# A change to a kernel

A Trainium2 kernel in Tile for eight cores. Each change is traced through the code before it is run; then its result is given, and at the end why.

## The reference

~~~python
import numpy as np
import jax
import jax.numpy as jnp
def _softmax(x, axis=-1):
    return jax.nn.softmax(x, axis=axis)
def _gelu(x):
    return jax.nn.gelu(x, approximate=True)
def _silu(x):
    return jax.nn.silu(x)
def _sigmoid(x):
    return jax.nn.sigmoid(x)
def _layernorm(x, axis=-1, eps=1e-05):
    m = jnp.mean(x, axis=axis, keepdims=True)
    v = jnp.var(x, axis=axis, keepdims=True)
    return (x - m) / jnp.sqrt(v + eps)
def _scatter_add(tgt, idx, src, axis=0):
    return tgt.at[idx].add(src)
def _segment_sum(src, seg, n):
    return jax.ops.segment_sum(src, seg, n)
kernel_name = 'mk_rec_standalone_d1_rec_r8_607844'
def setup_float32(seed: int=0):
    np.random.seed(seed)
    _w = jnp.asarray
    def _rec_inputs():
        import jax
        import jax.numpy as jnp
        _rk = jax.random.key(0)
        r_feature_emb = -0.000292821 + 1.00034 * jax.random.normal(jax.random.fold_in(_rk, 1), (2048, 32, 64), jnp.float32)
        return r_feature_emb
    r_feature_emb = _rec_inputs()
    def _L0_rec_setup():
        import jax, jax.numpy as jnp
        import numpy as np
        NUM_FIELDS = 32
        EMBED_DIM = 64
        INTERACT_DIM = NUM_FIELDS * (NUM_FIELDS - 1) // 2
        key = jax.random.key(0)
        k1, k2 = jax.random.split(key)
        feature_emb = jax.random.normal(k1, (256, NUM_FIELDS, EMBED_DIM), dtype=jnp.float32)
        std = float(np.sqrt(2.0 / (EMBED_DIM + EMBED_DIM)))
        bilinear_W = jax.random.normal(k2, (INTERACT_DIM, EMBED_DIM, EMBED_DIM), dtype=jnp.float32) * std
        return {'feature_emb': feature_emb, 'bilinear_W': bilinear_W}
    _L0_rec_all = _L0_rec_setup()
    _L0_rec_in = {k: v for k, v in _L0_rec_all.items() if k in ('bilinear_W',)}
    del _L0_rec_all
    return {'r_feature_emb': r_feature_emb, 'L0_rec_bilinear_W': _L0_rec_in['bilinear_W']}
def reference_float32(r_feature_emb, L0_rec_bilinear_W):
    import jax
    import jax.numpy as jnp
    def _L0_rec_ref(feature_emb, bilinear_W):
        import jax, jax.numpy as jnp
        import numpy as np
        NUM_FIELDS = 32
        EMBED_DIM = 64
        INTERACT_DIM = NUM_FIELDS * (NUM_FIELDS - 1) // 2
        nf = feature_emb.shape[1]
        i_idx, j_idx = jnp.triu_indices(nf, k=1)
        v_i = feature_emb[:, i_idx, :]
        v_j = feature_emb[:, j_idx, :]
        proj = jnp.einsum('bpd,pde->bpe', v_i, bilinear_W)
        return proj * v_j
    y = _L0_rec_ref(r_feature_emb, L0_rec_bilinear_W)
    return y
_drawn_inputs = setup_float32
def setup_float32(seed=0):
    import zlib
    import numpy as np
    out = dict(_drawn_inputs(seed))
    spreads = {}
    factors = {}
    for name, (base, spread) in spreads.items():
        noise = np.random.default_rng([zlib.crc32(name.encode()), seed]).standard_normal(out[name].shape)
        drawn = base * np.exp(spread * noise) if base else spread * noise
        out[name] = jnp.asarray(drawn.astype(out[name].dtype))
    for name, factor in factors.items():
        out[name] = (out[name] * factor).astype(out[name].dtype)
    return out
def setup_inputs():
    return {k: jnp.asarray(v).astype(jnp.bfloat16) for k, v in setup_float32(0).items()}
def reference(**inputs):
    out = reference_float32(**{k: v.astype(jnp.float32) for k, v in inputs.items()})
    return jax.tree.map(lambda v: v.astype(jnp.bfloat16), out)
~~~

## The kernel

This version passes the check below.

~~~python
from concourse import mybir
from concourse.libnrt import PhysicalAddress, get_dma_mask_from_physical, logical_to_physical_core_id
from concourse.masks import make_identity
NF, D = 32, 64
NP = NF * (NF - 1) // 2
OFF = [sum(NF - 1 - k for k in range(i)) for i in range(NF)]
T = 2
RP = 16
NB = 3
BF = mybir.dt.bfloat16
F32 = mybir.dt.float32
def input_shard_spec():
    return {"r_feature_emb": (("core_a", "core_b", "hbm"), None, None)}
def lowest(mask, n):
    got = 0
    for b in range(16):
        if mask >> b & 1 and got.bit_count() < n:
            got |= 1 << b
    assert got.bit_count() == n
    return got
def segments(p0, p1):
    segs = []
    for i in range(NF - 1):
        a, b = max(p0, OFF[i]), min(p1, OFF[i] + NF - 1 - i)
        if a < b:
            segs.append((i, i + 1 + a - OFF[i], a, b))
    return segs
def kernel(tc, ins, outs):
    nc = tc.nc
    x, w, out = ins["r_feature_emb"], ins["L0_rec_bilinear_W"], outs[0]
    wcol = {}
    ncol = [0, 0]
    for i in range(NF - 1):
        wcol[i] = ncol[i % 2]
        ncol[i % 2] += NF - 1 - i
    with (
        tc.sbuf_pool(name="const", bufs=1) as const,
        tc.sbuf_pool(name="mine", bufs=3) as minep,
        tc.psum_pool(name="ps", bufs=3) as ps,
        tc.psum_pool(name="pst", bufs=2) as pst,
    ):
        ident = const.tile([128, 128], BF, name="ident")
        make_identity(nc, ident[:])
        v = const.tile([128, T, NF, D], BF, name="v")
        vt = const.tile([128, T, NF // 2, 128], BF, name="vt")
        wt = const.tile([128, max(ncol), D], BF, name="wt")
        recv = [const.tile([128, 7, T, RP * D], BF, name=f"recv{k}") for k in range(NB)]
        for t in range(T):
            nc.scalar.dma_start(out=v[:, t], in_=x[t * 128:(t + 1) * 128])
        for i in range(NF - 1):
            n, h = NF - 1 - i, 64 * (i % 2)
            nc.scalar.dma_start(
                out=wt[h:h + 64, wcol[i]:wcol[i] + n, :],
                in_=w[OFF[i]:OFF[i] + n].rearrange("p d e -> d p e"),
            )
        for t in range(T):
            for g in range(4):
                pt = pst.tile([128, 4, 128], BF, name="pt")
                for q in range(4):
                    f = 2 * (4 * g + q)
                    nc.tensor.transpose(pt[:, q], v[:, t, f:f + 2, :].rearrange("p f d -> p (f d)"), ident[:])
                nc.scalar.copy(out=vt[:, t, 4 * g:4 * g + 4], in_=pt[:])
        with tc.collective(
            replica_groups=[list(range(8))], sems=2 * NB, shared_outs=[r[:] for r in recv]
        ) as cc:
            recv_sem, credit = cc.sems[:NB], cc.sems[NB:]
            for r in range(NP // RP):
                p0, k = r * RP, r % NB
                m = minep.tile([128, T, RP * D], BF, name="m")
                for t in range(T):
                    for i, j, a, b in segments(p0, p0 + RP):
                        n = b - a
                        h = 64 * (i % 2)
                        acc = ps.tile([128, RP * D], F32, name="acc")
                        for c in range(0, n, 8):
                            e = min(n, c + 8)
                            wc = wcol[i] + a - OFF[i]
                            nc.tensor.matmul(
                                acc[:, c * D:e * D],
                                lhsT=vt[h:h + 64, t, i // 2],
                                rhs=wt[h:h + 64, wc + c:wc + e, :].rearrange("p q e -> p (q e)"),
                                start=True, stop=True,
                            )
                        nc.vector.tensor_mul(
                            m[:, t, (a - p0) * D:(b - p0) * D],
                            acc[:, :n * D],
                            v[:, t, j:j + n, :].rearrange("p f d -> p (f d)"),
                        )
                for arm in tc.SwitchCoreId([mybir.EngineType.Pool, mybir.EngineType.SP], n=128):
                    rank, base = arm.logical % 8, arm.logical - arm.logical % 8
                    if rank == 0:
                        if r >= NB:
                            for s in range(1, 8):
                                pa = PhysicalAddress.from_phys(logical_to_physical_core_id(base + s, arm.node_id_4))
                                mask = get_dma_mask_from_physical(arm.pa.phys, pa.phys)
                                cc.remote_sem_update(
                                    credit[k], pid=pa.pnc, routing_id=pa.rid,
                                    dma_engine_mask=lowest(mask, 1), release=[recv[k][:]],
                                )
                        nc.sync.dma_start(
                            out=out[0:256, p0:p0 + RP, :].rearrange("(t p) q e -> p t (q e)", p=128),
                            in_=m[:],
                        )
                        cc.wait_inc(recv_sem[k], 8 * 7, acquire=[recv[k][:]])
                        nc.sync.dma_start(
                            out=out[256:2048, p0:p0 + RP, :].rearrange("(s p) q e -> p s (q e)", p=128),
                            in_=recv[k][:].rearrange("p s t f -> p (s t) f"),
                        )
                    else:
                        pa = PhysicalAddress.from_phys(logical_to_physical_core_id(base, arm.node_id_4))
                        mask = get_dma_mask_from_physical(arm.pa.phys, pa.phys)
                        if r >= NB:
                            cc.wait_inc(credit[k], 1, block_collective=True)
                        cc.remote_dma(
                            recv[k][:, rank - 1], m[:], remote_sem=recv_sem[k],
                            pid=pa.pnc, routing_id=pa.rid, dma_engine_mask=lowest(mask, 8),
                        )
~~~

## The check

Each version is built for the chip and then run in the instruction-level simulator with its race detector on. The run must end, and the outputs must be finite and agree with the reference within bounds. A version can fail by a data race, a semaphore race, a deadlock, NaN or inf, wrong values, a read of memory that it has not written, or a refusal by the build. The simulator fills memory that was never written with NaN and refuses most reads of bytes that still belong to an earlier tile. Tile gives a tile its slot at its first write; tiles of one tag take their slots in the order in which the code first writes them, while other ready work may be reordered; a deadlock over slots is found when the kernel is built. The race detector takes semaphore waits and drains, with what follows from them, as order. Queue order serves between TensorE's matmuls and transposes, except in the row-tile case below; on another engine it does not order a compute instruction's write after an earlier compute instruction's read, whatever the distance. It also counts as data races, when nothing orders them, two engines on one PSUM bank and 32-partition quadrant, reads included; two matmuls from different row tiles of one tiling mode into one bank and quadrant; and two Pool instructions in which different Q7 cores both read or both write the same 16 partitions, the cores being counted from each operand's start partition. A wait on an engine's compute instruction covers its earlier compute instructions. Most reads of SBUF or PSUM bytes last written under another tensor's name are refused, padding included.

## Change 1, to the kernel above

~~~diff
--- before.py
+++ after.py
@@ -2,11 +2,16 @@
 from concourse.libnrt import PhysicalAddress, get_dma_mask_from_physical, logical_to_physical_core_id
 from concourse.masks import make_identity
 NF, D = 32, 64
+OFF = [sum(NF - 1 - k for k in range(i)) for i in range(NF)]
 NP = NF * (NF - 1) // 2
-OFF = [sum(NF - 1 - k for k in range(i)) for i in range(NF)]
+NQ = NF // 2
 T = 2
-RP = 16
-NB = 3
+RP = 8
+NB = 8
+ROUNDS = [4, 4] + [8] * 61
+SEPARATE = 6
+AHEAD = 6
+SIGNAL = 2
 BF = mybir.dt.bfloat16
 F32 = mybir.dt.float32
 def input_shard_spec():
@@ -28,90 +33,108 @@
 def kernel(tc, ins, outs):
     nc = tc.nc
     x, w, out = ins["r_feature_emb"], ins["L0_rec_bilinear_W"], outs[0]
-    wcol = {}
-    ncol = [0, 0]
-    for i in range(NF - 1):
-        wcol[i] = ncol[i % 2]
-        ncol[i % 2] += NF - 1 - i
+    start = [sum(ROUNDS[:r]) for r in range(len(ROUNDS))]
+    assert sum(ROUNDS) == NP
+    wbase = [sum(NF - 1 - 2 * k for k in range(q)) for q in range(NQ)]
+    first = [max(r for r in range(len(ROUNDS)) if start[r] <= OFF[2 * q]) for q in range(NQ)]
+    def wload(eng, i):
+        n, h, c = NF - 1 - i, 64 * (i % 2), wbase[i // 2]
+        return eng.dma_start(
+            out=wt[h:h + 64, c:c + n, :], in_=w[OFF[i]:OFF[i] + n].rearrange("p d e -> d p e")
+        )
     with (
         tc.sbuf_pool(name="const", bufs=1) as const,
-        tc.sbuf_pool(name="mine", bufs=3) as minep,
-        tc.psum_pool(name="ps", bufs=3) as ps,
+        tc.psum_pool(name="ps", bufs=5) as ps,
         tc.psum_pool(name="pst", bufs=2) as pst,
     ):
         ident = const.tile([128, 128], BF, name="ident")
+        v = const.tile([128, T, NF, D], BF, name="v")
+        vt = const.tile([128, NQ, T, 128], BF, name="vt")
+        wt = const.tile([128, NQ * NQ, D], BF, name="wt")
+        recv = [const.tile([128, 8 * T * RP * D], BF, name=f"recv{k}") for k in range(NB)]
         make_identity(nc, ident[:])
-        v = const.tile([128, T, NF, D], BF, name="v")
-        vt = const.tile([128, T, NF // 2, 128], BF, name="vt")
-        wt = const.tile([128, max(ncol), D], BF, name="wt")
-        recv = [const.tile([128, 7, T, RP * D], BF, name=f"recv{k}") for k in range(NB)]
-        for t in range(T):
-            nc.scalar.dma_start(out=v[:, t], in_=x[t * 128:(t + 1) * 128])
-        for i in range(NF - 1):
-            n, h = NF - 1 - i, 64 * (i % 2)
-            nc.scalar.dma_start(
-                out=wt[h:h + 64, wcol[i]:wcol[i] + n, :],
-                in_=w[OFF[i]:OFF[i] + n].rearrange("p d e -> d p e"),
-            )
-        for t in range(T):
-            for g in range(4):
-                pt = pst.tile([128, 4, 128], BF, name="pt")
-                for q in range(4):
-                    f = 2 * (4 * g + q)
-                    nc.tensor.transpose(pt[:, q], v[:, t, f:f + 2, :].rearrange("p f d -> p (f d)"), ident[:])
-                nc.scalar.copy(out=vt[:, t, 4 * g:4 * g + 4], in_=pt[:])
+        nc.sync.dma_start(out=v[:, 0], in_=x[0:128])
+        nc.sync.dma_start(out=v[:, 1], in_=x[128:256])
+        wload(nc.sync, 0)
+        wload(nc.sync, 1)
+        for q in range(NQ):
+            nc.gpsimd.memset(wt[64:128, wbase[q] + NF - 2 - 2 * q, :], 0.0)
+        warm = const.tile([128, 1], BF, name="warm")
+        nc.scalar.copy(out=warm[:], in_=ident[:, 0:1])
+        def transposes(q):
+            pt = pst.tile([128, T, 128], BF, name="pt")
+            for t in range(T):
+                nc.tensor.transpose(pt[:, t], v[:, t, 2 * q:2 * q + 2, :].rearrange("p f d -> p (f d)"), ident[:])
+            nc.scalar.copy(out=vt[:, q], in_=pt[:])
+        transposes(0)
+        muls = []
+        stores = []
+        sync = mybir.DependencyInfo(mybir.DependencyClass.Sync, mybir.DependencyReason.DATA)
         with tc.collective(
-            replica_groups=[list(range(8))], sems=2 * NB, shared_outs=[r[:] for r in recv]
+            replica_groups=[list(range(8))], sems=2 * NB + NQ - 1, shared_outs=[r[:] for r in recv] + [wt[:]]
         ) as cc:
-            recv_sem, credit = cc.sems[:NB], cc.sems[NB:]
-            for r in range(NP // RP):
-                p0, k = r * RP, r % NB
-                m = minep.tile([128, T, RP * D], BF, name="m")
+            recv_sem, credit, wsem = cc.sems[:NB], cc.sems[NB:2 * NB], [None] + cc.sems[2 * NB:]
+            for r, n in enumerate(ROUNDS):
+                p0, k = start[r], r % NB
+                slot = recv[k][:, :8 * T * n * D].rearrange("p (s t f) -> p s t f", s=8, t=T)
+                for q in range(1, NQ):
+                    if max(0, first[q] - 2) == r:
+                        transposes(q)
                 for t in range(T):
-                    for i, j, a, b in segments(p0, p0 + RP):
-                        n = b - a
-                        h = 64 * (i % 2)
+                    for i, j, a, b in segments(p0, p0 + n):
+                        h, c = 64 * (i % 2), wbase[i // 2] + a - OFF[i]
                         acc = ps.tile([128, RP * D], F32, name="acc")
-                        for c in range(0, n, 8):
-                            e = min(n, c + 8)
-                            wc = wcol[i] + a - OFF[i]
-                            nc.tensor.matmul(
-                                acc[:, c * D:e * D],
-                                lhsT=vt[h:h + 64, t, i // 2],
-                                rhs=wt[h:h + 64, wc + c:wc + e, :].rearrange("p q e -> p (q e)"),
-                                start=True, stop=True,
-                            )
-                        nc.vector.tensor_mul(
-                            m[:, t, (a - p0) * D:(b - p0) * D],
-                            acc[:, :n * D],
-                            v[:, t, j:j + n, :].rearrange("p f d -> p (f d)"),
+                        nc.tensor.matmul(
+                            acc[:, :(b - a) * D],
+                            lhsT=vt[h:h + 64, i // 2, t],
+                            rhs=wt[h:h + 64, c:c + b - a, :].rearrange("p q e -> p (q e)"),
+                            start=True, stop=True,
                         )
+                        mul = nc.vector.tensor_mul(
+                            slot[:, 0, t, (a - p0) * D:(b - p0) * D],
+                            acc[:, :(b - a) * D],
+                            v[:, t, j:j + b - a, :].rearrange("p f d -> p (f d)"),
+                        )
+                muls.append(mul)
+                loads = [q for q in range(1, NQ) if max(0, first[q] - AHEAD) == r]
+                sends = [q for q in range(1, NQ) if max(1, first[q] - AHEAD + 2) == r]
                 for arm in tc.SwitchCoreId([mybir.EngineType.Pool, mybir.EngineType.SP], n=128):
                     rank, base = arm.logical % 8, arm.logical - arm.logical % 8
                     if rank == 0:
                         if r >= NB:
-                            for s in range(1, 8):
-                                pa = PhysicalAddress.from_phys(logical_to_physical_core_id(base + s, arm.node_id_4))
-                                mask = get_dma_mask_from_physical(arm.pa.phys, pa.phys)
-                                cc.remote_sem_update(
-                                    credit[k], pid=pa.pnc, routing_id=pa.rid,
-                                    dma_engine_mask=lowest(mask, 1), release=[recv[k][:]],
-                                )
+                            signal = cc.remote_sem_update_broadcast(credit[k], release=[slot[:, 1:8]])
+                            assert signal.ins.remote_sem_inc() == 8 * SIGNAL
+                            cc.wait_inc(credit[k], SIGNAL, acquire_for_writing=[warm[:]])
+                        for q in sends:
+                            cc.wait_inc(wsem[q], 8, acquire=[wt[:, wbase[q]:wbase[q] + NF - 1 - 2 * q, :]])
+                        if r < SEPARATE:
+                            nc.sync.dma_start(
+                                out=out[0:256, p0:p0 + n, :].rearrange("(t p) q e -> p t (q e)", p=128),
+                                in_=slot[:, 0],
+                            )
+                        s = 1 if r < SEPARATE else 0
+                        cc.wait_inc(recv_sem[k], 8 * 7, acquire=[slot[:, 1:8]])
                         nc.sync.dma_start(
-                            out=out[0:256, p0:p0 + RP, :].rearrange("(t p) q e -> p t (q e)", p=128),
-                            in_=m[:],
-                        )
-                        cc.wait_inc(recv_sem[k], 8 * 7, acquire=[recv[k][:]])
-                        nc.sync.dma_start(
-                            out=out[256:2048, p0:p0 + RP, :].rearrange("(s p) q e -> p s (q e)", p=128),
-                            in_=recv[k][:].rearrange("p s t f -> p (s t) f"),
+                            out=out[256 * s:2048, p0:p0 + n, :].rearrange("(s p) q e -> p s (q e)", p=128),
+                            in_=slot[:, s:8].rearrange("p s t f -> p (s t) f"),
                         )
                     else:
                         pa = PhysicalAddress.from_phys(logical_to_physical_core_id(base, arm.node_id_4))
-                        mask = get_dma_mask_from_physical(arm.pa.phys, pa.phys)
+                        mask = lowest(get_dma_mask_from_physical(arm.pa.phys, pa.phys), 8)
+                        for q in loads:
+                            for i in (2 * q, 2 * q + 1):
+                                if i < NF - 1:
+                                    wload(nc.sync, i)
                         if r >= NB:
-                            cc.wait_inc(credit[k], 1, block_collective=True)
+                            cc.wait_inc(credit[k], SIGNAL, block_collective=True)
                         cc.remote_dma(
-                            recv[k][:, rank - 1], m[:], remote_sem=recv_sem[k],
-                            pid=pa.pnc, routing_id=pa.rid, dma_engine_mask=lowest(mask, 8),
+                            slot[:, rank], slot[:, 0], remote_sem=recv_sem[k],
+                            pid=pa.pnc, routing_id=pa.rid, dma_engine_mask=mask,
                         )
+                        for q in sends:
+                            if rank == 1 + q % 7:
+                                piece = wt[:, wbase[q]:wbase[q] + NF - 1 - 2 * q, :]
+                                cc.remote_dma(
+                                    piece, piece, remote_sem=wsem[q],
+                                    pid=pa.pnc, routing_id=pa.rid, dma_engine_mask=mask,
+                                )
~~~

### Trace

1. Hunks in order.
 - Constants: `RP` 16→8, `NB` 3→8, `ROUNDS = [4, 4] + [8] * 61`, plus `SEPARATE`, `AHEAD`, `SIGNAL`.
 - Weight columns: `wbase[q]` gives one column range per field pair. `first[q]` is the round in which pair q starts.
 - Pools: `mine` goes, `ps` has 5 bufs. `recv{k}` is flat with eight sections and section 0 is the local product. `vt` is reordered.
 - Start: only `wload` 0 and 1 run up front, on SP. Pool zeroes padding in `wt`. `warm` is new. Transposes move into the rounds.
 - Collective: `wt` joins `shared_outs`, and there are 15 `wsem`.
 - Rank 0: a broadcast credit, a wait on its own credit, `wsem` waits, and a merged store from round 6.
 - Other ranks: weight loads, credit waits of 2, the product sent from `slot[:, 0]`, and weight pieces forwarded to rank 0.

2. Coverage. `sum(ROUNDS)` = 8 + 488 = 496 = `NP`, so the assert holds. `start` is 0, 4, 8, 16, ..., that is 8(r-1) from round 2, and the last is round 62 at 488. `segments(0,4)` gives (0,1,0,4). Round 5 covers 32..40 inside field 1. Round 62 covers 488..496, ending with field 30 at 495. Each segment has at most 8 pairs, so the output is at most 512 fp32 columns, one bank. `ps` 5 plus `pst` 2 makes 7 of 8 banks.

3. Weight layout. `wbase` sums 31, 29, ..., 1, in total 256 = `NQ * NQ`. Pair q has 31-2q columns. The lower half is filled by field 2q, and the upper half by field 2q+1 with 30-2q columns. The upper half lacks index 30-2q, exactly the column in `memset(wt[64:128, wbase[q] + NF - 2 - 2 * q, :], 0.0)`. For q=15 that is column 255, index 0, and field 31 is skipped by `if i < NF - 1`. Thus a forwarded piece holds no unwritten byte. The matmul reads `wt[h:h + 64, c:c + b - a, :]` within its own field, and `lhsT` and `rhs` both start at h.

4. Is `wt` present before use? For q=1, OFF[2]=61, so `first` is 8, with loads at round 2, sends and rank 0's acquire at round 4, and use at 8. For q=15, OFF[30]=495, so `first` is 62, with loads at 56, sends at 58, use at 62. The clamped formulas never put a send before its load. On rank 0 the `acquire=[wt[...]]` wait stands ahead of the matmul in code, so Tile sees a write before the read. One sender, `1 + q % 7`, adds 8 through eight engines, and the wait is for 8. Each `wsem` serves once.

5. Can a forwarded piece meet rank 0's own memset? Both write the padding column. The memsets stand before `tc.collective`, and `wt[:]` is among its `shared_outs`. The entry handshake itself is not printed. Listing the whole tile is the declaration that the peers' writes must come after the local accesses that stand before `tc.collective`. No later local write to columns of q≥1 exists on rank 0, since `loads` run only in the other arm.

6. Transposes. q=0 is done before the collective, q=1 at round 6, q=15 at round 60, always two rounds before use. Two 128-wide bf16 outputs fill 256 aligned elements of one bank, with an even count and unit step, so the PSUM warning on 2-byte transposes is met. ScalarE copies the whole `vt[:, q]`. Matmuls of row tiles 0 and 64 go to different `acc` tiles. A reused bank passes through the reading multiply first.

7. The change of slot layout. Does round 8 on `recv0` collide with round 0? With n=4 a section has 512 elements, so the remote data lies in 512..4095. With n=8 the local section is 0..1023 and the remote sections are 1024..8191. Rank 0's round-8 multiply therefore overwrites rank 1's round-0 section. The acquire in round 0 covers 512..4095, and the store reads the same range, so the multiply depends on both by tile history. The credit in round 8 has `release=[slot[:, 1:8]]`, 1024..8191, which overlaps that one store DMA. Remote writes begin at 1024, so none lands outside the released range. Round 9 on `recv1` repeats this, and from round 10 the layouts agree.

8. Sender side. The multiply of round r+8 rewrites section 0, which the earlier `remote_dma` reads. The source is a Tile operand, so the write waits for that read. No peer writes a sender's `recv`.

9. Receive semaphore. Seven senders with eight engines give 56, and the wait is `8 * 7`. May increments of round 16 meet the wait of round 8? A sender needs credit 16, which is released after store 8, which follows the acquire of round 8. That closes it.

10. Credits. `assert signal.ins.remote_sem_inc() == 8 * SIGNAL` gives 16 over eight cores, 2 each including rank 0. Senders wait for 2, and rank 0 consumes its own 2 with `acquire_for_writing=[warm[:]]`. On senders, the broadcast of round 16 follows store 8, whose 56 increments follow every sender's credit wait, tied to the send by `block_collective=True`. On rank 0 the own wait of round 8 is tied only to `warm`, not to `slot`. Is it ordered with the self-increment of round 16? It stands eight switch blocks earlier in program order. If the collective's instructions share Pool's queue, the wait has passed before the next broadcast issues. The helper's engine is not printed, so this is the least firm order here.

11. Deadlock. In round r rank 0 issues the credit first, then waits for its own credit, then `wsem`, then `recv_sem`. Senders need only that credit to send data and then the pieces. At round 4 (q=1) no credit is needed, and at round 58 (q=15) credit 58 precedes the `wsem` wait. The release needs store r-8 only. No cycle appears.

12. Stores. For r<6 rows 0..255 and 256..2047 go separately. From round 6, s=0 and `slot[:, 0:8]` gives 16 row blocks of 128 = 2048 rows, section s matching rows 256s. Both the multiply and the acquire are inputs of the merged DMA.

13. Space and leftovers. `recv` takes 8 × 16384 = 131072 bytes, `wt` 32768, `v` 8192, `vt` 8192, and the small tiles little. That is near 180 KB against about 208 KiB usable. `muls`, `stores` and `sync` are filled or built but never used, so they add no edge. The edges found above need none of them. The VectorE multiply takes one PSUM input and writes bf16 to SBUF, which is legal.

14. Weighing. No certain fault was met. The riskiest new access is the remote write over bytes that had the other layout in rounds 0 and 1, closed by `release=[slot[:, 1:8]]` and the acquire of the smaller slot. The remaining doubt is a semaphore race on rank 0's own credit wait, or a builder rule about the broadcast. The forecast is a pass.

Verdict before the run: it passes the check (chance of passing: 75 in 100).

### Result

The version passed the check.

## Why change 1 passed

A near version failed with a semaphore race:

~~~text
concourse.bass_interp.WorkerRaceCondition: Worker process crashed during simulation: 1 (exit code 1)
Worker 1 raised bass_rust.SemaphoreRace: SP (I-89521) waits for semaphore $115 collective_14_88 >= 14, which can be met by core 0 (I-3679) (incremented it to 2) and also by Pool (I-44677) (incremented it to 28): on hardware the wait may pass after either.
~~~

From that version to this one:

~~~diff
--- before.py
+++ after.py
@@ -12,4 +12,5 @@
 SEPARATE = 6
 AHEAD = 6
+SIGNAL = 2
 BF = mybir.dt.bfloat16
 F32 = mybir.dt.float32
@@ -102,5 +103,7 @@
                     if rank == 0:
                         if r >= NB:
-                            cc.remote_sem_update_broadcast(credit[k], release=[slot[:, 1:8]])
+                            signal = cc.remote_sem_update_broadcast(credit[k], release=[slot[:, 1:8]])
+                            assert signal.ins.remote_sem_inc() == 8 * SIGNAL
+                            cc.wait_inc(credit[k], SIGNAL, acquire_for_writing=[warm[:]])
                         for q in sends:
                             cc.wait_inc(wsem[q], 8, acquire=[wt[:, wbase[q]:wbase[q] + NF - 1 - 2 * q, :]])
@@ -124,5 +127,5 @@
                                     wload(nc.sync, i)
                         if r >= NB:
-                            cc.wait_inc(credit[k], 2, block_collective=True)
+                            cc.wait_inc(credit[k], SIGNAL, block_collective=True)
                         cc.remote_dma(
                             slot[:, rank], slot[:, 0], remote_sem=recv_sem[k],
~~~

The place easiest to break is core 0's own count on `credit[k]`. `cc.remote_sem_update_broadcast(credit[k], release=[slot[:, 1:8]])` raises it on all eight cores: the assert gives 8 * 2 = 16 in all, 2 each, and core 0 is a receiver.

In the near version the rank-0 arm announced nothing, while the other arm announced 2. Where the arms join, the smaller arm's count is padded up to the larger. Rounds 8 to 62 give slots 0 to 6 seven credits each, so 14. Core 0 then got 14 from its own broadcasts and 14 from padding, which is the message's `>= 14` with core 0 raising it "to 2" and Pool "to 28". Either source could meet that wait. A sender's arm is the larger one and is not padded, so its total stays at 14 and a count of 28 fits core 0 alone.

`cc.wait_inc(credit[k], SIGNAL, acquire_for_writing=[warm[:]])` makes both arms announce 2 per credit, so no padding is needed and only broadcasts supply the 14. It executes nothing in the loop and no later write of `warm` exists, so its effect is the count, which the kernel's end waits for. The deciding rule is how the arms' counts are joined, and the message matches it. The simulator pass settles nothing about the chip.

The trace in hindsight. Step 10 found the right line but gave the wrong reason. It treated the own credit wait as an executed wait and rested on a guess about Pool's queue; equal announced totals, with no padding, are what protect it.

False in step 10: "rank 0 consumes its own 2" there. That call only declares the count, and the wait comes at the kernel's end. Also false there: "the wait has passed before the next broadcast issues", since the call puts no wait in Pool's queue.

False in step 11: "then waits for its own credit, then `wsem`, then `recv_sem`". Those calls hold no engine; later accesses of the acquired buffers wait, and so does the kernel's end, and `warm` has no later access.

The result settles, for the simulator and build, the doubt over rank 0's credit and the broadcast rule. Steps 7 and 9 hold on recount: 512 and 1024 elements per section, 7 * 8 = 56.

To carry over. When a point-to-point credit inside core-specific arms becomes a broadcast that also reaches its sender, check that the sender's arm announces the same count, since the join otherwise pads it with increments that compete with the broadcast's own.
